# First layer norm: statistics, mean/variance and rstd kept for one group instead of all tiles, with a smaller first load of x

A Trainium2 kernel in raw Bass, reviewed for correctness before it was run.

## The reference

~~~python
import numpy as np
import jax
import jax.numpy as jnp
def _softmax(x, axis=-1):
    return jax.nn.softmax(x, axis=axis)
def _gelu(x):
    return jax.nn.gelu(x, approximate=True)
def _silu(x):
    return jax.nn.silu(x)
def _sigmoid(x):
    return jax.nn.sigmoid(x)
def _layernorm(x, axis=-1, eps=1e-05):
    m = jnp.mean(x, axis=axis, keepdims=True)
    v = jnp.var(x, axis=axis, keepdims=True)
    return (x - m) / jnp.sqrt(v + eps)
def _scatter_add(tgt, idx, src, axis=0):
    return tgt.at[idx].add(src)
def _segment_sum(src, seg, n):
    return jax.ops.segment_sum(src, seg, n)
kernel_name = 'mk_flamingo_gated_d1_seqx_r8_5c1ed3'
def setup_inputs(seed: int=0):
    np.random.seed(seed)
    _w = jnp.asarray
    def _rec_inputs():
        import jax
        import jax.numpy as jnp
        _rk = jax.random.key(seed)
        x = -0.0002928 + 1 * jax.random.normal(jax.random.fold_in(_rk, 1), (32, 128, 128), jnp.float32)
        _lenS = 128 - jax.random.randint(jax.random.fold_in(_rk, 7), (32,), 0, max(1, 128 // 4) + 1, jnp.int32)
        _lenS2 = 128 - jax.random.randint(jax.random.fold_in(_rk, 8), (32,), 0, max(1, 128 // 4) + 1, jnp.int32)
        _ctx_1024P = jax.random.normal(jax.random.fold_in(_rk, 11), (32, 16, 128), jnp.float32)
        _ctx_1024c = jax.random.dirichlet(jax.random.fold_in(_rk, 511), 0.3 * jnp.ones((16,), jnp.float32), (32, 128))
        _ctx_1024t = jnp.einsum('bsk,bkd->bsd', _ctx_1024c, _ctx_1024P)
        _ctx_1024t = _ctx_1024t * jax.lax.rsqrt(jnp.mean(jnp.square(_ctx_1024t)) + 1e-12) * 0.953939
        ctx_1024 = -1.39393e-06 + 0.999914 * (_ctx_1024t + 0.3 * jax.random.normal(jax.random.fold_in(_rk, 611), (32, 128, 128), jnp.float32))
        _validS = jnp.arange(128)[None, :] < _lenS[:, None]
        _validS2 = jnp.arange(128)[None, :] < _lenS2[:, None]
        _causal = jnp.tril(jnp.ones((128, 128), dtype=bool))
        mask_BxSxS2_bk1 = jnp.broadcast_to(_validS2[:, None, :], (32, 128, 128))
        _g = jax.random.normal(jax.random.fold_in(_rk, 9001), (2, 1), jnp.float32)
        _g = jnp.sign(_g) * jnp.maximum(jnp.abs(_g), 1.0) + (_g == 0) * 1.0
        g_xattn = _g[0]
        g_ffn = _g[1]
        return (x, ctx_1024, mask_BxSxS2_bk1, g_xattn, g_ffn)
    x, ctx_1024, mask_BxSxS2_bk1, g_xattn, g_ffn = _rec_inputs()
    def _L0_xattn_setup():
        import jax, jax.numpy as jnp
        import numpy as np
        B, S, D, H = (2, 256, 128, 16)
        HD = D // H
        def _split_heads(x):
            b, s, _ = x.shape
            return x.reshape(b, s, H, HD).transpose(0, 2, 1, 3)
        key = jax.random.key(seed)
        ks = jax.random.split(key, 12)
        scale = 1.0 / np.sqrt(D)
        inp = {'query': jax.random.normal(ks[0], (B, S, D), jnp.float32), 'key': jax.random.normal(ks[1], (B, S, D), jnp.float32), 'value': jax.random.normal(ks[2], (B, S, D), jnp.float32), 'mask': jnp.broadcast_to(jnp.triu(jnp.ones((S, S), jnp.bool_), k=1), (B, S, S)), 'Wq': jax.random.normal(ks[3], (D, D), jnp.float32) * scale, 'bq': jnp.zeros((D,), jnp.float32), 'Wk': jax.random.normal(ks[4], (D, D), jnp.float32) * scale, 'bk': jnp.zeros((D,), jnp.float32), 'Wv': jax.random.normal(ks[5], (D, D), jnp.float32) * scale, 'bv': jnp.zeros((D,), jnp.float32), 'Wo': jax.random.normal(ks[6], (D, D), jnp.float32) * scale, 'bo': jnp.zeros((D,), jnp.float32)}
        return inp
    _L0_xattn_all = _L0_xattn_setup()
    _L0_xattn_in = {k: v for k, v in _L0_xattn_all.items() if k in ('Wq', 'bq', 'Wk', 'bk', 'Wv', 'bv', 'Wo', 'bo')}
    del _L0_xattn_all
    def _L0_ffn_setup():
        import jax, jax.numpy as jnp
        import numpy as np
        MAX_THRESHOLD = 0.125
        key = jax.random.key(seed)
        ks = jax.random.split(key, 5)
        B, S, D, FF, E = (2, 256, 128, 512, 8)
        sd = 1.0 / np.sqrt(D)
        sf = 1.0 / np.sqrt(FF)
        return {'inputs': jax.random.normal(ks[0], (B, S, D), dtype=jnp.float32), 'Wg': jax.random.normal(ks[1], (D, E), dtype=jnp.float32) * sd, 'bg': jnp.zeros((E,), dtype=jnp.float32), 'Wt': jax.random.normal(ks[2], (D, 1), dtype=jnp.float32) * sd, 'bt': jnp.zeros((1,), dtype=jnp.float32), 'W1': jax.random.normal(ks[3], (E, D, FF), dtype=jnp.float32) * sd, 'b1': jnp.zeros((E, FF), dtype=jnp.float32), 'W2': jax.random.normal(ks[4], (E, FF, D), dtype=jnp.float32) * sf, 'b2': jnp.zeros((E, D), dtype=jnp.float32)}
    _L0_ffn_all = _L0_ffn_setup()
    _L0_ffn_in = {k: v for k, v in _L0_ffn_all.items() if k in ('Wg', 'bg', 'Wt', 'bt', 'W1', 'b1', 'W2', 'b2')}
    del _L0_ffn_all
    return {'x': x, 'ctx_1024': ctx_1024, 'mask_BxSxS2_bk1': mask_BxSxS2_bk1, 'g_xattn': g_xattn, 'g_ffn': g_ffn, 'L0_xattn_Wq': _L0_xattn_in['Wq'], 'L0_xattn_bq': _L0_xattn_in['bq'], 'L0_xattn_Wk': _L0_xattn_in['Wk'], 'L0_xattn_bk': _L0_xattn_in['bk'], 'L0_xattn_Wv': _L0_xattn_in['Wv'], 'L0_xattn_bv': _L0_xattn_in['bv'], 'L0_xattn_Wo': _L0_xattn_in['Wo'], 'L0_xattn_bo': _L0_xattn_in['bo'], 'L0_ffn_Wg': _L0_ffn_in['Wg'], 'L0_ffn_bg': _L0_ffn_in['bg'], 'L0_ffn_Wt': _L0_ffn_in['Wt'], 'L0_ffn_bt': _L0_ffn_in['bt'], 'L0_ffn_W1': _L0_ffn_in['W1'], 'L0_ffn_b1': _L0_ffn_in['b1'], 'L0_ffn_W2': _L0_ffn_in['W2'], 'L0_ffn_b2': _L0_ffn_in['b2']}
def reference(x, ctx_1024, mask_BxSxS2_bk1, g_xattn, g_ffn, L0_xattn_Wq, L0_xattn_bq, L0_xattn_Wk, L0_xattn_bk, L0_xattn_Wv, L0_xattn_bv, L0_xattn_Wo, L0_xattn_bo, L0_ffn_Wg, L0_ffn_bg, L0_ffn_Wt, L0_ffn_bt, L0_ffn_W1, L0_ffn_b1, L0_ffn_W2, L0_ffn_b2):
    import jax
    import jax.numpy as jnp
    def _L0_xattn_ref(query, key, value, mask, Wq, bq, Wk, bk, Wv, bv, Wo, bo):
        import jax, jax.numpy as jnp
        import numpy as np
        B, S, D, H = (2, 256, 128, 16)
        HD = D // H
        def _split_heads(x):
            b, s, _ = x.shape
            return x.reshape(b, s, H, HD).transpose(0, 2, 1, 3)
        q = _split_heads(query @ Wq.T + bq)
        k = _split_heads(key @ Wk.T + bk)
        v = _split_heads(value @ Wv.T + bv)
        scores = jnp.einsum('bhqd,bhkd->bhqk', q, k) / jnp.sqrt(jnp.float32(HD))
        scores = jnp.where(mask[:, None, :, :], jnp.finfo(scores.dtype).min, scores)
        attn = jax.nn.softmax(scores, axis=-1)
        ctx = jnp.einsum('bhqk,bhkd->bhqd', attn, v)
        merged = ctx.transpose(0, 2, 1, 3).reshape(query.shape[0], -1, D)
        out = merged @ Wo.T + bo
        return out
    def _L0_ffn_ref(inputs, Wg, bg, Wt, bt, W1, b1, W2, b2):
        import jax, jax.numpy as jnp
        import numpy as np
        MAX_THRESHOLD = 0.125
        x = inputs.reshape(-1, inputs.shape[-1])
        gate = jax.nn.softmax(x @ Wg + bg, axis=-1)
        thr = jax.nn.sigmoid(x @ Wt + bt) * MAX_THRESHOLD
        adapted = gate - thr
        mask = (adapted >= 0).astype(x.dtype)
        w = adapted * mask
        s = jnp.sum(w, axis=-1, keepdims=True)
        s = jnp.where(s == 0, jnp.ones_like(s), s)
        w = w / s
        h = jax.nn.gelu(jnp.einsum('td,edf->etf', x, W1) + b1[:, None, :])
        eo = jnp.einsum('etf,efd->etd', h, W2) + b2[:, None, :]
        out = jnp.einsum('te,etd->td', w, eo)
        return out.reshape(inputs.shape)
    x = x + jnp.tanh(g_xattn[0]) * _L0_xattn_ref(_layernorm(x, axis=-1), ctx_1024, ctx_1024, mask_BxSxS2_bk1, L0_xattn_Wq, L0_xattn_bq, L0_xattn_Wk, L0_xattn_bk, L0_xattn_Wv, L0_xattn_bv, L0_xattn_Wo, L0_xattn_bo)
    x = x + jnp.tanh(g_ffn[0]) * _L0_ffn_ref(_layernorm(x, axis=-1), L0_ffn_Wg, L0_ffn_bg, L0_ffn_Wt, L0_ffn_bt, L0_ffn_W1, L0_ffn_b1, L0_ffn_W2, L0_ffn_b2)
    return x
_drawn_inputs = setup_inputs
def setup_inputs(seed=0):
    import zlib
    import numpy as np
    out = dict(_drawn_inputs(seed))
    spreads = {'L0_xattn_bq': (0.0, 0.363),
     'L0_xattn_bk': (0.0, 0.8),
     'L0_xattn_bv': (0.0, 0.1),
     'L0_xattn_bo': (0.0, 0.1),
     'L0_ffn_bg': (0.0, 0.365),
     'L0_ffn_b1': (0.0, 0.1),
     'L0_ffn_b2': (0.0, 0.1)}
    factors = {}
    for name, (base, spread) in spreads.items():
        noise = np.random.default_rng([zlib.crc32(name.encode()), seed]).standard_normal(out[name].shape)
        drawn = base * np.exp(spread * noise) if base else spread * noise
        out[name] = jnp.asarray(drawn.astype(out[name].dtype))
    for name, factor in factors.items():
        out[name] = (out[name] * factor).astype(out[name].dtype)
    return out
~~~

## The kernel before

This version passed the check below.

Parts that the change does not touch are left out, as marked.

~~~python
from contextlib import ExitStack
import concourse.bass as bass
from concourse import mybir
F32 = mybir.dt.float32
F32R = mybir.dt.float32r
BF16 = mybir.dt.bfloat16
U8 = mybir.dt.uint8
I32 = mybir.dt.int32
ALU = mybir.AluOpType
ACT = mybir.ActivationFunctionType
AX = mybir.AxisListType
P = 128
B, S, D = 32, 128, 128
H, HD = 16, 8
E, FF = 8, 512
TOK = B * S
GB = 2
GT = GB * S
NG = B // GB
SLABS, ROWS = 4, 4
COMBOS = 4
FC = FF // P
CH = E * FC
BT = 512
NB = TOK // BT
TPB = BT // P
LAG = 4
HBUF = 8
WBUF = 4
NGATE = E + 1
EPS = 1e-5
SCALE = float(HD) ** -0.5
MASKED = -(2.0 ** 126)
MAX_THRESHOLD = 0.125
NW = 2 * E
BANKS = [["p45", "inputs", "x2T", "p01"],
         ["p67", "max0", "p23"],
         ["v", "heads", "merged", "gate", "wo"]]
AHEAD = {"p45": 1, "p67": 1, "v": 1, "inputs": 2, "x2T": -1, "max0": 1, "heads": 0,
         "p01": 2, "merged": 0, "p23": 2, "gate": -1, "wo": 0}
FIRST, LAST = -3, NG
STEADY = (2, NG - 3)
def bank_of(what):
    return [what in order for order in BANKS].index(True)
def fills(what, it):
    order = BANKS[bank_of(what)]
    at = order.index(what)
    counts = [AHEAD[w] + (1 if k <= at else 0) for k, w in enumerate(order)]
    if isinstance(it, int):
        return sum(min(max(it + c, 0), NG) for c in counts)
    return it * len(order) + sum(counts)
def group_at(it, ahead):
    if isinstance(it, int):
        g = it + ahead
        return g if 0 <= g < NG else None
    return it + ahead
def gated_block(nc, a):
# ... lines 58 to 60 left out
    with ctx:
        def sb(name, shape, dt, stack=ctx):
            return stack.enter_context(nc.sbuf_tensor(name, shape, dt))
        def sem(name):
            return ctx.enter_context(nc.semaphore(name))
        x_all = sb("x_all", [P, B, D], F32)
        x2_high = sb("x2_high", [P, TOK], F32R)
        x2_low = sb("x2_low", [P, TOK], F32R)
# ... lines 69 to 85 left out
        ctx_sb = sa("ctx_sb", [P, GB, D], F32)
        xn = sa("xn", [P, GB, D], F32)
        inT_high = sa("inT_high", [P, 2 * GT], F32R)
        inT_low = sa("inT_low", [P, 2 * GT], F32R)
# ... lines 90 to 93 left out
        masked_ident = sa("masked_ident", [P, P], BF16)
        wqk_raw = probs[:, 0, 0:2 * SLABS * P]
        wv_raw = probs[:, 1, 0:P]
        wqk_high = sa("wqk_high", [P, 2 * SLABS * P], F32R)
        wqk_low = sa("wqk_low", [P, 2 * SLABS * P], F32R)
        wv_high = sa("wv_high", [P, P], F32R)
        wv_low = sa("wv_low", [P, P], F32R)
        wo_sb = sa("wo_sb", [P, P], F32)
        bqk = sa("bqk", [P, 2 * SLABS], F32)
        bqk_low = sa("bqk_low", [P, 2 * SLABS], F32)
        low_rows = sa("low_rows_sb", [P, 2 * SLABS], F32)
        bv_row = sa("bv_row", [P, P], F32)
        bo_row = sa("bo_row", [P, P], F32)
        bg_row = sa("bg_row", [P, NGATE], F32)
        wg_sb = sa("wg_sb", [P, NGATE], F32)
        stats = sa("stats", [P, B, 6], F32)
        mean_var = sa("mean_var", [P, B, 2], F32)
        rstd = sa("rstd", [P, B], F32)
        power = sa("power", [P, B], F32)
        neg_max = sa("neg_max", [P, GB, H], F32)
        max_parts = sa("max_parts", [P, GB, 2 * H], F32R)
        maxT = sa("maxT", [2 * H, GT], F32R)
        headsT = sa("headsT", [P, GB, 2 * P], F32)
        sums_r = sa("sums_r", [P, GB * H], F32)
        merged = sa("merged", [P, GB * H, HD], F32)
        mergedT = sa("mergedT", [P, GT], F32)
        x_biased = sa("x_biased", [P, GB, D], F32)
        stats2 = sa("stats2", [P, GB, 6], F32)
        mean_var2 = sa("mean_var2", [P, GB, 2], F32)
        rstd2 = sa("rstd2", [P, GB], F32)
        x2n = sa("x2n", [P, GB, D], F32)
        x2T = sa("x2T_sb", [P, GT], F32)
        w_raw = sa("w_raw", [P, 512], F32)
# ... lines 127 to 144 left out
        scores = psum_a.enter_context(nc.psum_tensor("scores", [P, 4, 512], F32))
        misc = psum_a.enter_context(nc.psum_tensor("misc", [P, 3, 512], F32))
        heads = psum_a.enter_context(nc.psum_tensor("heads", [P, GB, GT], F32))
        psum_a.close()
        psum_b = ExitStack()
        ps_h = psum_b.enter_context(nc.psum_tensor("ps_h", [P, 4, BT], F32))
        ps_t = psum_b.enter_context(nc.psum_tensor("ps_t", [P, 2, TPB, D], F32))
        ps_y = psum_b.enter_context(nc.psum_tensor("ps_y", [P, 2, BT], F32))
        psum_b.close()
        w_dram = nc.dram_tensor("w_scratch", (E, NB, TPB, P), F32)
        x_in = sem("x_in")
        x_more_in = sem("x_more_in")
        x_rest_in = sem("x_rest_in")
        waited = sem("waited")
# ... lines 159 to 166 left out
        qk_w_done = sem("qk_w_done")
        ln1_stats = sem("ln1_stats")
        ln1_aggr = sem("ln1_aggr")
        ln1_pool = sem("ln1_pool")
        ln1_done = sem("ln1_done")
        pad_done = sem("pad_done")
        xn_scaled = sem("xn_scaled")
        xn_done = sem("xn_done")
        high_done = sem("high_done")
        part_done = sem("part_done")
# ... lines 177 to 226 left out
        N_WTS_EARLY = 7 * 16
        N_WTS = 7 * 16
# ... lines 229 to 236 left out
        def misc_wait_free(eng, what, it):
            k = bank_of(what)
            n = fills(what, it)
            if not (isinstance(n, int) and n == 1):
                eng.wait_ge(misc_read[k], n - 1)
        def wait_count(eng, s, n):
            if not (isinstance(n, int) and n <= 0):
                eng.wait_ge(s, n)
        def fill_of(group, b, s):
# ... lines 246 to 251 left out
            for it in range(STEADY[1], LAST + 1):
                body(it)
        def wait_spare_loads(eng):
            eng.wait_ge(ctx_in, 16 * NG)
            eng.wait_ge(mask_in, 16 * NG)
            eng.wait_ge(w_in, 16 * NG)
        def loop_b(eng, body):
            body(0)
            body(1)
            with eng.Fori(2, NB) as g:
                body(g)
        @block.sync
        def _(sp):
            ctx_v = a["ctx"].rearrange("(g b p) d -> g p b d", p=P, b=GB)
            mask_v = a["mask"].rearrange("(g b) q k -> g q b k", b=GB)
            sp.dma_start(x_all[:, 0:2 * GB, :], a["x"][0:2 * GB * S, :].rearrange("(b p) d -> p b d", p=P)).then_inc(x_in, 16)
            sp.dma_start(ident[:], a["ident"]).then_inc(wts_early_in, 16)
            sp.dma_start(ctx_sb[:], ctx_v[0]).then_inc(ctx_in, 16)
            sp.dma_start(wqk_raw[:, SLABS * P:], a["wqk"][:, SLABS * P:]).then_inc(wts_early_in, 16)
            sp.dma_start(wqk_raw[:, 0:SLABS * P], a["wqk"][:, 0:SLABS * P]).then_inc(wts_early_in, 16)
            sp.dma_start(bqk[:], a["bqk"]).then_inc(wts_early_in, 16)
            sp.dma_start(low_rows[:], a["low_rows"]).then_inc(wts_early_in, 16)
            sp.dma_start(wv_raw, a["wvT"]).then_inc(wts_early_in, 16)
            sp.dma_start(gates[:], a["g"].partition_broadcast(P)).then_inc(wts_early_in, 16)
            sp.dma_start(mask_words[:], mask_v[0]).then_inc(mask_in, 16)
            sp.dma_start(x_all[:, 2 * GB:4 * GB, :], a["x"][2 * GB * S:4 * GB * S, :].rearrange("(b p) d -> p b d", p=P)).then_inc(x_more_in, 16)
            sp.dma_start(bv_row[:], a["bv"].partition_broadcast(P)).then_inc(wts_in, 16)
            sp.dma_start(bo_row[:], a["bo"].partition_broadcast(P)).then_inc(wts_in, 16)
            sp.dma_start(wo_sb[:], a["woT"]).then_inc(wts_in, 16)
            sp.dma_start(wg_sb[:], a["wg"]).then_inc(wts_in, 16)
            sp.dma_start(bg_row[:], a["bg"].partition_broadcast(P)).then_inc(wts_in, 16)
            sp.dma_start(b1_sb[:], a["b1"]).then_inc(wts_in, 16)
            sp.dma_start(b2_sb[:], a["b2"]).then_inc(wts_in, 16)
            sp.dma_start(w_raw[:], a["w_ffn"][0]).then_inc(w_in, 16)
            sp.dma_start(x_all[:, 4 * GB:, :], a["x"][4 * GB * S:, :].rearrange("(b p) d -> p b d", p=P)).then_inc(x_rest_in, 16)
            def max_rows(b):
                sp.dma_start(q_masked[24:26, :, :, b * S:(b + 1) * S].rearrange("p s r q -> p (s r) q").bitcast(F32),
                             maxT[:, b * S:(b + 1) * S].bitcast(F32)).then_inc(max_in[b], 16)
            def body(it):
                if (g := group_at(it, 0)) is not None:
                    sp.wait_ge(maxT1_done, g + 1)
                    settle(sp)
                    max_rows(1)
                if (g := group_at(it, 1)) is not None:
# ... lines 296 to 298 left out
                    settle(sp)
                    if isinstance(g, int) and g == 0:
                        sp.wait_ge(pad_done, 2)
                    else:
                        sp.wait_ge(scoresN_full[1], fill_of(g - 1, GB - 1, SLABS - 1))
                        settle(sp)
                    for r in range(ROWS):
                        rows = slice(32 * r, 32 * r + 32)
                        sp.dma_start(k_masked[rows, :, r, :].bitcast(F32), k_stack[rows, :, :].bitcast(F32)).then_inc(km_in, 16)
                if (g := group_at(it, 3)) is not None and not (isinstance(g, int) and g == 0):
                    misc_wait_full(sp, "inputs", it)
                    settle(sp)
                    sp.dma_start(ctx_sb[:], ctx_v[g] if isinstance(g, int) else ctx_v[bass.ds(g, 1)]).then_inc(ctx_in, 16)
                if (g := group_at(it, 1)) is not None:
                    misc_wait_read(sp, "p45", it)
                    settle(sp)
                    misc_wait_read(sp, "p67", it)
                    settle(sp)
                    if not (isinstance(g, int) and g == 0):
                        sp.wait_ge(scoresT_full[1], fill_of(g - 1, GB - 1, SLABS - 1))
                        settle(sp)
                    for r in range(ROWS):
                        rows = slice(32 * r, 32 * r + 24)
                        sp.dma_start(q_masked[rows, :, r, :].bitcast(F32), q_stack[rows, :, :].bitcast(F32)).then_inc(qm_in, 16)
                    sp.dma_start(k_cur[:].bitcast(F32), k_stack[:].bitcast(F32)).then_inc(kcur_in, 16)
                    misc_wait_read(sp, "max0", it)
                    settle(sp)
                    max_rows(0)
                if (g := group_at(it, 2)) is not None and not (isinstance(g, int) and g == 0):
                    sp.wait_ge(masknxt_done, g)
                    settle(sp)
                    sp.wait_ge(maskcur_done, g)
                    settle(sp)
                    sp.dma_start(mask_words[:], mask_v[g] if isinstance(g, int) else mask_v[bass.ds(g, 1)]).then_inc(mask_in, 16)
                    sp.wait_ge(wsplit_done, g)
                    settle(sp)
                    sp.dma_start(w_raw[:], a["w_ffn"][g] if isinstance(g, int) else a["w_ffn"][bass.ds(g, 1)]).then_inc(w_in, 16)
            loop(sp, body)
            out_v = a["out"].rearrange("(g t p) d -> g p t d", p=P, t=TPB)
# ... lines 338 to 342 left out
            def body_b(g):
                for e in range(E):
                    wait_count(sp, weighted_done, g * E + (e - WBUF + 1))
                    settle(sp)
                    sp.dma_start(w_row[:, e % WBUF, :],
                                 w_dram[e, bass.ds(g, 1), :, :].rearrange("g t p -> g (t p)").partition_broadcast(P)).then_inc(wrow_in[e % WBUF], 16)
                    if e == WBUF and not (isinstance(g, int) and g == 0):
                        sp.wait_ge(t_read, g)
                        settle(sp)
                        sp.dma_start(out_v[bass.ds(g - 1, 1)].rearrange("g p t d -> (g p) t d"), y_out[:]).then_inc(y_stored, 16)
            loop_b(sp, body_b)
            sp.wait_ge(t_read, NB)
            settle(sp)
            sp.dma_start(out_v[NB - 1], y_out[:]).then_inc(y_stored, 16)
            sp.wait_ge(y_stored, 16 * NB)
        @block.gpsimd
        def _(pool):
            nc.gpsimd.memset(power[:], -0.5).then_inc(const_pool, 1)
            nc.gpsimd.memset(v_pad[:], 0.0).then_inc(const_pool, 1)
            pool.wait_ge(const_pool, 2)
            vv = v_pad[:].rearrange("p b (hh o) c -> p (b hh) o c", o=2)
            nc.gpsimd.memset(vv[:, :, 0, 8:16], 1.0).then_inc(const_pool, 1)
            nc.gpsimd.memset(vv[:, :, 1, 24:32], 1.0).then_inc(const_pool, 1)
            nc.gpsimd.memset(k_masked[:].bitcast(F32), 0.0).then_inc(pad_done, 1)
            def first_norm(cols, tiles, done):
                pool.wait_ge(ln1_aggr, tiles)
                settle(pool)
                nc.gpsimd.tensor_scalar(rstd[:, cols], mean_var[:, cols, 1], EPS, 1.0, ALU.add, ALU.mult).then_inc(ln1_pool, 1)
                pool.wait_ge(ln1_pool, done - 1)
                settle(pool)
                n = 2 * GB if isinstance(cols, slice) else GB
                nc.gpsimd.tensor_tensor(rstd[:, cols], rstd[:, cols], power[:, 0:n], ALU.pow).then_inc(ln1_pool, 1)
                pool.wait_ge(ln1_pool, done)
                settle(pool)
            first_norm(slice(0, 2 * GB), 2 * GB, 2)
            for b in range(GB):
                nc.gpsimd.tensor_scalar(xn[:, b, :], x_all[:, b, :], mean_var[:, b, 0:1], rstd[:, b:b + 1],
                                        ALU.subtract, ALU.mult).then_inc(xn_done, 1)
            pool.wait_ge(wts_in, N_WTS)
            pool.wait_ge(qk_w_done, 1)
            nc.gpsimd.tensor_scalar(bo_row[:], bo_row[:], tanh_g[:, 0:1], 0.0, ALU.mult, ALU.add).then_inc(const_pool, 1)
            def body(it):
                if (g := group_at(it, 1)) is not None:
                    pool.wait_ge(w_in, 16 * g + 16)
                    settle(pool)
                    nc.gpsimd.tensor_copy(w_high[:, bass.ds(g, 1), :], w_raw[:]).then_inc(wsplit_high, 1)
                    if not (isinstance(g, int) and g == 0):
                        pool.wait_ge(scoresN_full[1], fill_of(g - 1, GB - 1, SLABS - 1))
                        settle(pool)
                    pool.wait_ge(mask_in, 16 * g + 16)
                    settle(pool)
                    nc.gpsimd.tensor_copy(mask_nxt[:], mask_words[:].bitcast(U8)).then_inc(masknxt_done, 1)
                if (g := group_at(it, -1)) is not None:
                    pool.wait_ge(var2_done, g + 1)
                    settle(pool)
                    nc.gpsimd.tensor_tensor(rstd2[:], rstd2[:], power[:, 0:GB], ALU.pow).then_inc(rstd2_done, 1)
                if (g := group_at(it, 1)) is not None:
                    pool.wait_ge(wsplit_high, g + 1)
                    settle(pool)
                    nc.gpsimd.tensor_tensor(w_low[:, bass.ds(g, 1), :], w_raw[:],
                                            w_high[:, bass.ds(g, 1), :].bitcast(F32), ALU.subtract).then_inc(wsplit_done, 1)
                    if not (isinstance(g, int) and g == 0):
                        pool.wait_ge(scoresT_full[1], fill_of(g - 1, GB - 1, SLABS - 1))
                        settle(pool)
                    nc.gpsimd.tensor_copy(mask_cur[:], mask_words[:].bitcast(U8)).then_inc(maskcur_done, 1)
                if (g := group_at(it, -1)) is not None:
                    pool.wait_ge(x2high_done, g + 1)
                    settle(pool)
                    nc.gpsimd.tensor_tensor(x2_low[:, bass.ds(g * GT, GT)], x2T[:],
                                            x2_high[:, bass.ds(g * GT, GT)].bitcast(F32), ALU.subtract).then_inc(x2low_done, 1)
                if (g := group_at(it, 3)) is not None and not (isinstance(g, int) and g == 0):
                    ts = bass.ds(g * GB, GB)
                    if not (isinstance(g, int) and g == 1):
                        first_norm(ts, g * GB + GB, 2 * g)
                    misc_wait_full(pool, "inputs", it)
                    settle(pool)
                    nc.gpsimd.tensor_tensor(xn[:], x_all[:, ts, :], mean_var[:, ts, 0:1].to_broadcast([P, GB, D]),
                                            ALU.subtract).then_inc(xn_scaled, 1)
                    pool.wait_ge(xn_scaled, g)
                    settle(pool)
                    nc.gpsimd.tensor_tensor(xn[:], xn[:], rstd[:, ts].unsqueeze(2).to_broadcast([P, GB, D]),
                                            ALU.mult).then_inc(xn_done, GB)
                if (g := group_at(it, 0)) is not None:
                    if not (isinstance(g, int) and g == 0):
                        misc_wait_read(pool, "wo", it - 1)
                        settle(pool)
                    nc.gpsimd.tensor_tensor(x_biased[:], x_all[:, bass.ds(g * GB, GB), :],
                                            bo_row[:].unsqueeze(1).to_broadcast([P, GB, D]), ALU.add).then_inc(biased_done, 1)
            pool.wait_ge(const_pool, 5)
            loop(pool, body)
            wait_spare_loads(pool)
            pool.wait_ge(x2high_done, NG)
            def body_b(g):
                for e in range(1, E):
                    pool.wait_ge(weighted_done, g * E + (e + 1))
                    if e > 1:
                        pool.wait_ge(added, g * (E - 1) + (e - 1))
                    nc.gpsimd.tensor_tensor(yT[:], yT[:], weighted[:, e % 2, :], ALU.add).then_inc(added, 1)
            loop_b(pool, body_b)
        @block.scalar
        def _(act):
# ... lines 444 to 455 left out
            def body(it):
                def parts(i, g):
                    what = f"p{i}{i + 1}"
                    misc_wait_full(act, what, it)
                    if i >= SLABS:
                        misc_wait_read(act, f"p{i - 4}{i - 3}", it - 1)
                    elif not (isinstance(g, int) and g == 0):
                        misc_wait_read(act, f"p{i + 4}{i + 5}", it)
                    for k in range(2):
# ... lines 465 to 481 left out
                if (g := group_at(it, -1)) is not None:
# ... lines 483 to 485 left out
                    misc_wait_read(act, "x2T", it)
                    nc.scalar.activation(x2_high[:, bass.ds(g * GT, GT)], x2T[:], ACT.Copy).then_inc(x2high_done, 1)
                if (g := group_at(it, 0)) is not None:
                    act.wait_ge(pv_done[1], g * GB + GB)
# ... lines 490 to 494 left out
                if (g := group_at(it, 2)) is not None:
                    if isinstance(g, int) and g == 0:
                        act.wait_ge(bias_low_done, 1)
                    parts(0, g)
# ... lines 499 to 517 left out
            act.wait_ge(wts_in, N_WTS)
            def body_b(g):
                for j in range(CH):
                    act.wait_ge(h_full, g * CH + (j + 1))
                    wait_count(act, low2_done, g * CH + (j - HBUF + 1))
                    nc.scalar.activation(h_sb[:, j % HBUF, :], ps_h[:, j % 4, :], ACT.Gelu_apprx_tanh,
                                         bias=b1_sb[:, j:j + 1]).then_inc(h_done, 1)
                    if j % 2 == 0:
                        wait_count(act, w2_done, g * CH + (j - HBUF + 1))
                        nc.scalar.activation(h_high[:, j % HBUF, :], ps_h[:, j % 4, :], ACT.Gelu_apprx_tanh,
                                             bias=b1_sb[:, j:j + 1]).then_inc(high_even, 1)
            loop_b(act, body_b)
        @block.vector
        def _(dve):
            dve.wait_ge(x_in, 16)
            for t in range(2 * GB):
                nc.vector.bn_stats(stats[:, t, :], x_all[:, t, :]).then_inc(ln1_stats, 1)
            for t in range(2 * GB):
                dve.wait_ge(ln1_stats, t + 1)
                nc.vector.bn_aggr(mean_var[:, t, :], stats[:, t, :]).then_inc(ln1_aggr, 1)
            nc.vector.memset(q_masked[:].bitcast(F32), 0.0).then_inc(pad_done, 1)
            dve.wait_ge(wts_early_in, N_WTS_EARLY)
            nc.vector.tensor_tensor(bqk_low[:], bqk[:], low_rows[:], ALU.mult).then_inc(bias_low_done, 1)
            dve.wait_ge(qk_w_done, 4)
            nc.vector.tensor_tensor(wqk_low[:], wqk_raw, wqk_high[:].bitcast(F32), ALU.subtract).then_inc(qk_w_done, 1)
            nc.vector.tensor_tensor(wv_low[:], wv_raw, wv_high[:].bitcast(F32), ALU.subtract).then_inc(qk_w_done, 1)
            def max_slab(group, b, s):
                dve.wait_ge(scoresN_full[s % 2], fill_of(group, b, s))
                nc.vector.tensor_reduce(neg_max[:, b, ROWS * s:ROWS * s + ROWS],
                                        scores[:, 2 + s % 2, :].rearrange("p (r k) -> p r k", k=S),
                                        AX.X, ALU.max, negate=True).then_inc(scoresN_read[s % 2], 1)
            def max_split(group, b):
                for u in range(2):
                    dve.wait_ge(scoresN_read[u], fill_of(group, b, SLABS - 1))
                nc.vector.tensor_copy(max_parts[:, b, 0:H], neg_max[:, b, :]).then_inc(maxhigh_done[b], 1)
                dve.wait_ge(maxhigh_done[b], group + 1)
                nc.vector.tensor_tensor(max_parts[:, b, H:2 * H], neg_max[:, b, :], max_parts[:, b, 0:H].bitcast(F32),
                                        ALU.subtract).then_inc(max_done[b], 1)
            def body(it):
                def stacks(i, g):
                    k = bank_of(f"p{i}{i + 1}")
                    dve.wait_ge(part_done, g * (2 * SLABS) + (i + 2))
                    if i < SLABS:
                        wait_count(dve, km_in, g * (ROWS * 16))
                        wait_count(dve, kcur_in, g * 16)
                    else:
                        wait_count(dve, qm_in, g * (ROWS * 16))
                    for j in (i, i + 1):
                        dst = (k_stack if j < SLABS else q_stack)[:, j % SLABS, :]
                        ins = nc.vector.scalar_tensor_tensor(dst, misc[:, k, (j - i) * GT:(j - i + 1) * GT], bqk[:, j:j + 1],
                                                             part[:, j % 4, :].bitcast(F32), ALU.add, ALU.subtract)
                    ins.then_inc(misc_read[k], 1)
                if (g := group_at(it, 1)) is not None:
                    stacks(2, g)
                if (g := group_at(it, -1)) is not None:
                    misc_wait_full(dve, "wo", it - 1)
                    dve.wait_ge(biased_done, g + 1)
                    nc.vector.scalar_tensor_tensor(x_all[:, bass.ds(g * GB, GB), :].rearrange("p b d -> p (b d)"),
                                                   misc[:, bank_of("wo"), 0:GT], tanh_g[:, 0:1], x_biased[:].rearrange("p b d -> p (b d)"),
                                                   ALU.mult, ALU.add).then_inc(misc_read[bank_of("wo")], 1)
                if (g := group_at(it, 3)) is not None and not (isinstance(g, int) and g < 2):
                    if isinstance(g, int) and g == 2:
                        dve.wait_ge(x_more_in, 16)
                    elif isinstance(g, int) and g == 4:
                        dve.wait_ge(x_rest_in, 16)
                    for b in range(GB):
                        t = bass.ds(g * GB + b, 1)
                        nc.vector.bn_stats(stats[:, t, :].rearrange("p b d -> p (b d)"), x_all[:, t, :].rearrange("p b d -> p (b d)")).then_inc(ln1_stats, 1)
                    for b in range(GB):
                        t = bass.ds(g * GB + b, 1)
                        dve.wait_ge(ln1_stats, g * GB + (b + 1))
                        settle(dve)
                        nc.vector.bn_aggr(mean_var[:, t, :].rearrange("p b d -> p (b d)"), stats[:, t, :].rearrange("p b d -> p (b d)")).then_inc(ln1_aggr, 1)
                if (g := group_at(it, 1)) is not None:
                    stacks(4, g)
                if (g := group_at(it, -1)) is not None:
                    misc_wait_read(dve, "wo", it - 1)
                    settle(dve)
                    for b in range(GB):
                        nc.vector.bn_stats(stats2[:, b, :], x_all[:, bass.ds(g * GB + b, 1), :].rearrange("p b d -> p (b d)")).then_inc(stats2_done, 1)
                    second_norm_var(g)
                if (g := group_at(it, 1)) is not None:
                    stacks(6, g)
                if (g := group_at(it, 2)) is not None:
                    dve.wait_ge(high_done, g + 1)
                    nc.vector.tensor_tensor(inT_low[:], misc[:, bank_of("inputs"), :], inT_high[:].bitcast(F32),
                                            ALU.subtract).then_inc(misc_read[bank_of("inputs")], 1)
                if (g := group_at(it, -1)) is not None:
                    for b in range(GB):
                        dve.wait_ge(rstd2_done, g + 1)
                        settle(dve)
                        t = bass.ds(g * GB + b, 1)
                        nc.vector.tensor_scalar(x2n[:, b, :], x_all[:, t, :].rearrange("p b d -> p (b d)"),
                                                mean_var2[:, b, 0:1], rstd2[:, b:b + 1], ALU.subtract, ALU.mult).then_inc(x2n_done, 1)
                if (g := group_at(it, 1)) is not None:
                    for s in range(SLABS):
                        max_slab(g, 0, s)
                    max_split(g, 0)
                    if isinstance(g, int) and g == 0:
                        dve.wait_ge(wts_in, N_WTS)
                        dve.wait_ge(const_pool, 4)
                    else:
                        dve.wait_ge(pv_done[1], g * GB)
                    misc_wait_full(dve, "v", it)
                    for b in range(GB):
                        dst = bass.AP(v_pad, b * H * 32, [[GB * H * 32, P], [64, H // 2], [48, 2], [1, HD]])
                        ins = nc.vector.tensor_tensor(dst, misc[:, bank_of("v"), b * D:(b + 1) * D].rearrange("p (h o d) -> p h o d", o=2, d=HD),
                                                      bv_row[:].rearrange("p (h o d) -> p h o d", o=2, d=HD), ALU.add)
                    ins.then_inc(misc_read[bank_of("v")], 1)
                    max_slab(g, 1, 0)
                    max_slab(g, 1, 1)
                if (g := group_at(it, 0)) is not None:
                    misc_wait_full(dve, "heads", it)
                    hv = misc[:, bank_of("heads"), :].rearrange("p (bh c) -> p bh c", c=16)
                    nc.vector.reciprocal(sums_r[:].unsqueeze(2), hv[:, :, 8:9]).then_inc(recip_done, 1)
                    dve.wait_ge(recip_done, g + 1)
                    nc.vector.tensor_tensor(merged[:], hv[:, :, 0:HD], sums_r[:].unsqueeze(2).to_broadcast([P, GB * H, HD]),
                                            ALU.mult).then_inc(misc_read[bank_of("heads")], 1)
                if (g := group_at(it, 1)) is not None:
                    max_slab(g, 1, 2)
                    max_slab(g, 1, 3)
                    max_split(g, 1)
                if (g := group_at(it, -1)) is not None:
                    misc_wait_full(dve, "gate", it)
                    nc.vector.tensor_tensor(logits[:, bass.ds(g * GB, GB), :],
                                            misc[:, bank_of("gate"), 0:GB * NGATE].rearrange("p (b e) -> p b e", e=NGATE),
                                            bg_row[:].unsqueeze(1).to_broadcast([P, GB, NGATE]), ALU.add).then_inc(misc_read[bank_of("gate")], 1)
                if (g := group_at(it, 2)) is not None:
                    stacks(0, g)
            def second_norm_var(prv):
                for b in range(GB):
                    dve.wait_ge(stats2_done, prv * GB + (b + 1))
                    settle(dve)
                    nc.vector.bn_aggr(mean_var2[:, b, :], stats2[:, b, :]).then_inc(aggr2_done, 1)
                dve.wait_ge(aggr2_done, prv * GB + GB)
                nc.vector.tensor_scalar(rstd2[:], mean_var2[:, :, 1], EPS, None, ALU.add).then_inc(var2_done, 1)
            loop(dve, body)
            steps = [0]
# ... lines 656 to 660 left out
            V = nc.vector
            misc_wait_read(dve, "gate", NG)
            step(V.tensor_reduce(g_max[:], logits[:, :, 0:E], AX.X, ALU.max))
            step(V.tensor_tensor(g_exp[:], logits[:, :, 0:E], g_max[:].unsqueeze(2).to_broadcast(wide), ALU.subtract))
            dve.wait_ge(g_act, 2)
            step(V.tensor_reduce(g_sum[:], g_exp[:], AX.X, ALU.add))
            step(V.reciprocal(g_sum[:], g_sum[:]))
            step(V.tensor_tensor(g_exp[:], g_exp[:], g_sum[:].unsqueeze(2).to_broadcast(wide), ALU.mult))
            step(V.tensor_scalar(g_thr[:], g_thr[:], 1.0 / MAX_THRESHOLD, 1.0 / MAX_THRESHOLD, ALU.mult, ALU.add))
            step(V.reciprocal(g_thr[:], g_thr[:]))
            step(V.tensor_tensor(g_exp[:], g_exp[:], g_thr[:].unsqueeze(2).to_broadcast(wide), ALU.subtract))
            step(V.tensor_scalar(g_exp[:], g_exp[:], 0.0, None, ALU.max))
            step(V.tensor_reduce(g_sum[:], g_exp[:], AX.X, ALU.add))
            step(V.tensor_scalar(g_max[:], g_sum[:], 0.0, None, ALU.is_equal))
            step(V.tensor_tensor(g_sum[:], g_sum[:], g_max[:], ALU.add))
            step(V.reciprocal(g_sum[:], g_sum[:]))
            step(V.tensor_scalar(g_sum[:], g_sum[:], tanh_g[:, 1:2], None, ALU.mult))
            step(V.tensor_tensor(g_exp[:], g_exp[:], g_sum[:].unsqueeze(2).to_broadcast(wide), ALU.mult))
            wait_spare_loads(dve)
            def finish(g):
                dve.wait_ge(t_full, g + 1)
                wait_count(dve, y_stored, g * 16)
                V.tensor_tensor(y_out[:], ps_t[:, 0, :, :], x_all[:, bass.ds(g * TPB, TPB), :], ALU.add).then_inc(t_read, 1)
            def combine(g, e):
                dve.wait_ge(w2_done, g * CH + FC * (e + 1))
# ... lines 686 to 693 left out
                V.scalar_tensor_tensor(dst, ps_y[:, e % 2, :], b2_sb[:, e:e + 1], w_row[:, e % WBUF, :],
                                       ALU.add, ALU.mult).then_inc(weighted_done, 1)
            def body_b(g):
                def high(j):
# ... lines 698 to 700 left out
                def low(j):
                    dve.wait_ge(high_odd if j % 2 else high_even, g * (CH // 2) + (j // 2 + 1))
                    V.tensor_tensor(h_low[:, j % HBUF, :], h_sb[:, j % HBUF, :], h_high[:, j % HBUF, :].bitcast(F32),
                                    ALU.subtract).then_inc(low2_done, 1)
# ... lines 705 to 717 left out
        def _(pe):
            mm = nc.tensor.matmul
            def body(it):
# ... lines 721 to 758 left out
                if (g := group_at(it, 2)) is not None:
                    pe.wait_ge(ctx_in, g * 16 + 16)
                    pe.wait_ge(xn_done, g * GB + GB)
                    turn("inputs", lambda b: ctx_sb[:, b, :] if b < GB else xn[:, b - GB, :], 2 * GB)
                if (g := group_at(it, 0)) is not None:
# ... lines 764 to 872 left out
            def second(g, j):
                e, f = divmod(j, FC)
                if f == 0:
                    wait_count(pe, weighted_done, g * E + (e - 1) if e >= 2 else g * E)
                pe.wait_ge(high_odd if j % 2 else high_even, g * (CH // 2) + (j // 2 + 1))
                pe.wait_ge(low2_done, g * CH + (j + 1))
                dst = ps_y[:, e % 2, :]
                cols = slice(f * P, (f + 1) * P)
                mm(dst, w_high[:, E + e, cols], h_high[:, j % HBUF, :], start=(f == 0), stop=False)
                mm(dst, w_high[:, E + e, cols], h_low[:, j % HBUF, :], start=False, stop=False)
                mm(dst, w_low[:, E + e, cols], h_high[:, j % HBUF, :], start=False, stop=(f == FC - 1)).then_inc(w2_done, 1)
            def untranspose(g):
                pe.wait_ge(added, (g + 1) * (E - 1))
# ... lines 886 to 889 left out
            def body_b(g):
                for j in range(CH):
                    e, f = divmod(j, FC)
                    wait_count(pe, h_done, g * CH + (j - 3) if j >= 4 else g * CH)
                    if j % 2 == 0:
                        wait_count(pe, high_even, g * (CH // 2) + (j - 4) // 2 + 1 if j >= 4 else g * (CH // 2))
                    dst = ps_h[:, j % 4, :]
                    cols = slice(f * P, (f + 1) * P)
                    xh, xl = x2_high[:, bass.ds(g * BT, BT)], x2_low[:, bass.ds(g * BT, BT)]
                    mm(dst, w_high[:, e, cols], xh, start=True, stop=False)
                    mm(dst, w_high[:, e, cols], xl, start=False, stop=False)
                    mm(dst, w_low[:, e, cols], xh, start=False, stop=True).then_inc(h_full, 1)
                    if j == 2 and not (isinstance(g, int) and g == 0):
                        untranspose(g - 1)
# ... lines 904 to 909 left out
def kernel(**inputs):
# ... lines 911 to 955 left out
    for name, arr in arrays.items():
        arr = np.ascontiguousarray(arr)
        feed[f"in_{name}"] = arr
        aps[name] = nc.dram_tensor(f"in_{name}", arr.shape, mybir.dt.from_np(arr.dtype), kind="ExternalInput").ap()
    aps["out"] = nc.dram_tensor("out_y", (TOK, D), F32, kind="ExternalOutput").ap()
# ... lines 961 to 964 left out
~~~

## The change

The first layer norm now keeps its statistics, mean/variance and rstd for one group of two tiles, where it kept them for all 32 tiles. The first load of x shrinks to group 0, so the vector engine can start sooner; groups 1 to 3 arrive with the second load. Group 1 joins the regular path of the loop, and `first_norm(g)` serves every group with the same counts. A wait on `xn_done` on the vector engine lets the small buffers be reused.

~~~diff
--- before.py
+++ after.py
@@ -105,11 +105,11 @@
         bv_row = sa("bv_row", [P, P], F32)
         bo_row = sa("bo_row", [P, P], F32)
         bg_row = sa("bg_row", [P, NGATE], F32)
         wg_sb = sa("wg_sb", [P, NGATE], F32)
-        stats = sa("stats", [P, B, 6], F32)
-        mean_var = sa("mean_var", [P, B, 2], F32)
-        rstd = sa("rstd", [P, B], F32)
+        stats = sa("stats", [P, GB, 6], F32)
+        mean_var = sa("mean_var", [P, GB, 2], F32)
+        rstd = sa("rstd", [P, GB], F32)
         power = sa("power", [P, B], F32)
         neg_max = sa("neg_max", [P, GB, H], F32)
         max_parts = sa("max_parts", [P, GB, 2 * H], F32R)
         maxT = sa("maxT", [2 * H, GT], F32R)
@@ -263,9 +263,9 @@
         @block.sync
         def _(sp):
             ctx_v = a["ctx"].rearrange("(g b p) d -> g p b d", p=P, b=GB)
             mask_v = a["mask"].rearrange("(g b) q k -> g q b k", b=GB)
-            sp.dma_start(x_all[:, 0:2 * GB, :], a["x"][0:2 * GB * S, :].rearrange("(b p) d -> p b d", p=P)).then_inc(x_in, 16)
+            sp.dma_start(x_all[:, 0:GB, :], a["x"][0:GB * S, :].rearrange("(b p) d -> p b d", p=P)).then_inc(x_in, 16)
             sp.dma_start(ident[:], a["ident"]).then_inc(wts_early_in, 16)
             sp.dma_start(ctx_sb[:], ctx_v[0]).then_inc(ctx_in, 16)
             sp.dma_start(wqk_raw[:, SLABS * P:], a["wqk"][:, SLABS * P:]).then_inc(wts_early_in, 16)
             sp.dma_start(wqk_raw[:, 0:SLABS * P], a["wqk"][:, 0:SLABS * P]).then_inc(wts_early_in, 16)
@@ -273,9 +273,9 @@
             sp.dma_start(low_rows[:], a["low_rows"]).then_inc(wts_early_in, 16)
             sp.dma_start(wv_raw, a["wvT"]).then_inc(wts_early_in, 16)
             sp.dma_start(gates[:], a["g"].partition_broadcast(P)).then_inc(wts_early_in, 16)
             sp.dma_start(mask_words[:], mask_v[0]).then_inc(mask_in, 16)
-            sp.dma_start(x_all[:, 2 * GB:4 * GB, :], a["x"][2 * GB * S:4 * GB * S, :].rearrange("(b p) d -> p b d", p=P)).then_inc(x_more_in, 16)
+            sp.dma_start(x_all[:, GB:4 * GB, :], a["x"][GB * S:4 * GB * S, :].rearrange("(b p) d -> p b d", p=P)).then_inc(x_more_in, 16)
             sp.dma_start(bv_row[:], a["bv"].partition_broadcast(P)).then_inc(wts_in, 16)
             sp.dma_start(bo_row[:], a["bo"].partition_broadcast(P)).then_inc(wts_in, 16)
             sp.dma_start(wo_sb[:], a["woT"]).then_inc(wts_in, 16)
             sp.dma_start(wg_sb[:], a["wg"]).then_inc(wts_in, 16)
@@ -363,19 +363,18 @@
             vv = v_pad[:].rearrange("p b (hh o) c -> p (b hh) o c", o=2)
             nc.gpsimd.memset(vv[:, :, 0, 8:16], 1.0).then_inc(const_pool, 1)
             nc.gpsimd.memset(vv[:, :, 1, 24:32], 1.0).then_inc(const_pool, 1)
             nc.gpsimd.memset(k_masked[:].bitcast(F32), 0.0).then_inc(pad_done, 1)
-            def first_norm(cols, tiles, done):
-                pool.wait_ge(ln1_aggr, tiles)
+            def first_norm(g):
+                pool.wait_ge(ln1_aggr, g * GB + GB)
                 settle(pool)
-                nc.gpsimd.tensor_scalar(rstd[:, cols], mean_var[:, cols, 1], EPS, 1.0, ALU.add, ALU.mult).then_inc(ln1_pool, 1)
-                pool.wait_ge(ln1_pool, done - 1)
+                nc.gpsimd.tensor_scalar(rstd[:], mean_var[:, :, 1], EPS, 1.0, ALU.add, ALU.mult).then_inc(ln1_pool, 1)
+                pool.wait_ge(ln1_pool, 2 * g + 1)
                 settle(pool)
-                n = 2 * GB if isinstance(cols, slice) else GB
-                nc.gpsimd.tensor_tensor(rstd[:, cols], rstd[:, cols], power[:, 0:n], ALU.pow).then_inc(ln1_pool, 1)
-                pool.wait_ge(ln1_pool, done)
+                nc.gpsimd.tensor_tensor(rstd[:], rstd[:], power[:, 0:GB], ALU.pow).then_inc(ln1_pool, 1)
+                pool.wait_ge(ln1_pool, 2 * g + 2)
                 settle(pool)
-            first_norm(slice(0, 2 * GB), 2 * GB, 2)
+            first_norm(0)
             for b in range(GB):
                 nc.gpsimd.tensor_scalar(xn[:, b, :], x_all[:, b, :], mean_var[:, b, 0:1], rstd[:, b:b + 1],
                                         ALU.subtract, ALU.mult).then_inc(xn_done, 1)
             pool.wait_ge(wts_in, N_WTS)
@@ -411,17 +410,16 @@
                     nc.gpsimd.tensor_tensor(x2_low[:, bass.ds(g * GT, GT)], x2T[:],
                                             x2_high[:, bass.ds(g * GT, GT)].bitcast(F32), ALU.subtract).then_inc(x2low_done, 1)
                 if (g := group_at(it, 3)) is not None and not (isinstance(g, int) and g == 0):
                     ts = bass.ds(g * GB, GB)
-                    if not (isinstance(g, int) and g == 1):
-                        first_norm(ts, g * GB + GB, 2 * g)
+                    first_norm(g)
                     misc_wait_full(pool, "inputs", it)
                     settle(pool)
-                    nc.gpsimd.tensor_tensor(xn[:], x_all[:, ts, :], mean_var[:, ts, 0:1].to_broadcast([P, GB, D]),
+                    nc.gpsimd.tensor_tensor(xn[:], x_all[:, ts, :], mean_var[:, :, 0:1].to_broadcast([P, GB, D]),
                                             ALU.subtract).then_inc(xn_scaled, 1)
                     pool.wait_ge(xn_scaled, g)
                     settle(pool)
-                    nc.gpsimd.tensor_tensor(xn[:], xn[:], rstd[:, ts].unsqueeze(2).to_broadcast([P, GB, D]),
+                    nc.gpsimd.tensor_tensor(xn[:], xn[:], rstd[:].unsqueeze(2).to_broadcast([P, GB, D]),
                                             ALU.mult).then_inc(xn_done, GB)
                 if (g := group_at(it, 0)) is not None:
                     if not (isinstance(g, int) and g == 0):
                         misc_wait_read(pool, "wo", it - 1)
@@ -529,11 +527,11 @@
             loop_b(act, body_b)
         @block.vector
         def _(dve):
             dve.wait_ge(x_in, 16)
-            for t in range(2 * GB):
+            for t in range(GB):
                 nc.vector.bn_stats(stats[:, t, :], x_all[:, t, :]).then_inc(ln1_stats, 1)
-            for t in range(2 * GB):
+            for t in range(GB):
                 dve.wait_ge(ln1_stats, t + 1)
                 nc.vector.bn_aggr(mean_var[:, t, :], stats[:, t, :]).then_inc(ln1_aggr, 1)
             nc.vector.memset(q_masked[:].bitcast(F32), 0.0).then_inc(pad_done, 1)
             dve.wait_ge(wts_early_in, N_WTS_EARLY)
@@ -574,21 +572,22 @@
                     dve.wait_ge(biased_done, g + 1)
                     nc.vector.scalar_tensor_tensor(x_all[:, bass.ds(g * GB, GB), :].rearrange("p b d -> p (b d)"),
                                                    misc[:, bank_of("wo"), 0:GT], tanh_g[:, 0:1], x_biased[:].rearrange("p b d -> p (b d)"),
                                                    ALU.mult, ALU.add).then_inc(misc_read[bank_of("wo")], 1)
-                if (g := group_at(it, 3)) is not None and not (isinstance(g, int) and g < 2):
-                    if isinstance(g, int) and g == 2:
+                if (g := group_at(it, 3)) is not None and not (isinstance(g, int) and g == 0):
+                    if isinstance(g, int) and g == 1:
                         dve.wait_ge(x_more_in, 16)
                     elif isinstance(g, int) and g == 4:
                         dve.wait_ge(x_rest_in, 16)
                     for b in range(GB):
                         t = bass.ds(g * GB + b, 1)
-                        nc.vector.bn_stats(stats[:, t, :].rearrange("p b d -> p (b d)"), x_all[:, t, :].rearrange("p b d -> p (b d)")).then_inc(ln1_stats, 1)
+                        nc.vector.bn_stats(stats[:, b, :], x_all[:, t, :].rearrange("p b d -> p (b d)")).then_inc(ln1_stats, 1)
+                    dve.wait_ge(xn_done, g * GB)
+                    settle(dve)
                     for b in range(GB):
-                        t = bass.ds(g * GB + b, 1)
                         dve.wait_ge(ln1_stats, g * GB + (b + 1))
                         settle(dve)
-                        nc.vector.bn_aggr(mean_var[:, t, :].rearrange("p b d -> p (b d)"), stats[:, t, :].rearrange("p b d -> p (b d)")).then_inc(ln1_aggr, 1)
+                        nc.vector.bn_aggr(mean_var[:, b, :], stats[:, b, :]).then_inc(ln1_aggr, 1)
                 if (g := group_at(it, 1)) is not None:
                     stacks(4, g)
                 if (g := group_at(it, -1)) is not None:
                     misc_wait_read(dve, "wo", it - 1)
~~~

## The check

The check is the build for the chip, then a run in the instruction-level simulator with its race detector on. The run must end, and the outputs must be finite and agree with the reference within bounds. The ways it can end:

A. it passes
B. a data race: two accesses to the same memory (SBUF, PSUM or DRAM) that nothing orders, a PSUM bank conflict among them
C. a semaphore race: a wait that different increments can meet, or an increment or clear that is not ordered with a wait and can change what the wait sees
D. deadlock or hang: instructions wait on each other for ever, whether the build finds the cycle, the simulator stops, or the run times out
E. NaN or inf turns up in an output or on the way
F. wrong values: finite, but they differ from the reference by more than the check allows
G. a read of memory that was never written or still holds another tile's data, or an access out of bounds
H. the build refuses the kernel: no space, an operand or instruction that the hardware rules do not allow, or a check of the builder such as low-precision accumulation
I. the chip stops the program with an error

## The review, before the run

**`mean_var` (written by DVE, read by Pool).** The last Pool reader for group g-1 is the subtraction into `xn`. It precedes the multiply that raises `xn_done`. DVE now runs `dve.wait_ge(xn_done, g * GB)` before `bn_aggr` overwrites the buffer. Group 0 gives two increments of 1 and each later group gives `GB`, so the value 2g means exactly that groups 0 to g-1 are finished. Safe.

**`rstd` (Pool only).** The rewrite for group g follows `pool.wait_ge(ln1_aggr, g * GB + GB)`. Those increments come after DVE's `xn_done` wait, so the earlier reads of `rstd` are complete by semaphore, not only by Pool program order. The Trainium skill's GPSIMD page says consecutive Pool instructions do not order the eight cores against each other, though here each core meets only its own partitions. The in-place `pow` is fenced by `2 * g + 1` and `2 * g + 2`.

**`stats` (DVE only).** The new `bn_stats` stands before the `xn_done` wait, so it overwrites what the previous group's `bn_aggr` read.
- Write after write is covered, because DVE waited on `ln1_stats` before each `bn_aggr`.
- Write after read is covered by semaphores from `it` = 1. `biased_done` comes from a Pool instruction that follows `first_norm`, which waited on `ln1_aggr`.
- The Trainium skill's VectorE page says the next op does not start until the pipe empties, which is enough when the read is the older access. The hazard that page measured is read after write, and the `ln1_stats` waits cover that.

This is the place that deserves the least trust, since a detector that wants a semaphore for a same-engine write after read would report it.

**Counts.**
- `ln1_stats` and `ln1_aggr` are 2 after the prologue and 2g+2 after group g. The waits ask for `g * GB + (b + 1)` and `g * GB + GB`.
- `ln1_pool` is 2 after group 0 and rises by 2 per group.
- `xn_scaled` rises once per g ≥ 1 and is awaited at g.
- Groups 1 to 4 run as static trips (`it` = -2 to 1), groups 5 to 15 in the loop, and `it` = 13 gives no group. All agree.

**Deadlock.** The new edge is DVE waiting for Pool's previous trip.
- At `it` = -2 it needs only Pool's prologue, which needs `ln1_aggr` 2 from DVE's prologue.
- At `it` = -1 it needs 4. Pool needs `ln1_aggr` 4 and the first "inputs" fill, which uses group 0 and an empty bank.
- At `it` = 0 it needs 6. Pool needs the fill of group 1's inputs. DVE has already passed `stacks(2, 1)`, which could not finish without that fill.
- From `it` = 1, DVE has already waited on `biased_done` for a Pool instruction issued after the `xn` multiply in question, so the wait adds nothing.

No cycle is found.

**Loads of x.** Tiles 0–1 come under `x_in`, tiles 2–7 under `x_more_in`, and the rest under `x_rest_in`. DVE waits at g == 1 and g == 4, both static trips. Pool's reads of `x_all` inherit these waits through `ln1_aggr`. No tile is read before its load.

**Shapes and build.** `mean_var[:, :, 1]` is [P, 2], matching `rstd[:]` and `power[:, 0:GB]`. Both broadcasts give [P, 2, 128]. `stats[:, b, :]` is a static slice of 6, the form the prologue already used. `2 * g + 1` is the same kind of loop expression as before.

**Memory layout.** The attention-phase buffers shrink by about 1 KB per partition, so expert-phase buffers that share the space may overlay different neighbours. `wait_spare_loads`, `x2high_done` and the matmul chain appear to order the phases whatever the addresses are. The allocations are partly out of sight, so a small doubt remains.

**Numerics.** The arithmetic and operand order per tile are unchanged; only group 1's `rstd` is computed in a separate call.

Chances: A 0.78, B 0.11, C 0.02, D 0.04, E 0.01, F 0.02, G 0.01, H 0.01, I 0.00

Forecast: A

## The result

The version failed with a data race.

~~~text
RaceCondition: Single-core race (core 0)
WRITE(stats) without proper synchronization with prior op READ(stats) which is DVE instruction #3, but this WRITE is only synchronized with DVE instructions through #2.
Prior Instruction I-1759 : DVE BNStatsAggregate wait:S[ln1_stats]>=1 out=[dt.float32@mean_var_set:[[4, 128], [1, 2]]] in=[dt.float32@stats_set:[[12, 128], [1, 6]]]  update:S[ln1_aggr]++1
Current Instruction I-1769 : DVE BNStats wait:S[x_more_in]>=16 out=[dt.float32@stats_set:[[12, 128], [1, 6]]] in=[dt.float32@x_all_set+256:[[4096, 128], [1, 128]]]  update:S[ln1_stats]++1
~~~

## The repair

A later version passed the same check. Against the failing version:

~~~diff
--- before.py
+++ after.py
@@ -572,18 +572,20 @@
                     dve.wait_ge(biased_done, g + 1)
                     nc.vector.scalar_tensor_tensor(x_all[:, bass.ds(g * GB, GB), :].rearrange("p b d -> p (b d)"),
                                                    misc[:, bank_of("wo"), 0:GT], tanh_g[:, 0:1], x_biased[:].rearrange("p b d -> p (b d)"),
                                                    ALU.mult, ALU.add).then_inc(misc_read[bank_of("wo")], 1)
                 if (g := group_at(it, 3)) is not None and not (isinstance(g, int) and g == 0):
                     if isinstance(g, int) and g == 1:
                         dve.wait_ge(x_more_in, 16)
                     elif isinstance(g, int) and g == 4:
                         dve.wait_ge(x_rest_in, 16)
+                    dve.wait_ge(ln1_aggr, g * GB)
+                    settle(dve)
                     for b in range(GB):
                         t = bass.ds(g * GB + b, 1)
                         nc.vector.bn_stats(stats[:, b, :], x_all[:, t, :].rearrange("p b d -> p (b d)")).then_inc(ln1_stats, 1)
                     dve.wait_ge(xn_done, g * GB)
                     settle(dve)
                     for b in range(GB):
                         dve.wait_ge(ln1_stats, g * GB + (b + 1))
                         settle(dve)
                         nc.vector.bn_aggr(mean_var[:, b, :], stats[:, b, :]).then_inc(ln1_aggr, 1)
~~~

## Why

**The lines.** The change shrinks `stats` from `[P, B, 6]` to `[P, GB, 6]`. Before, each of the 32 tiles had its own six columns, so no `bn_stats` wrote columns that an earlier `bn_aggr` had read. Now `nc.vector.bn_stats(stats[:, b, :], ...)` writes the same two slots for every group. Nothing was added before it to order that write after the previous group's `bn_aggr`.

**The order of events.** The vector engine's prologue issues `bn_stats` for tiles 0 and 1 (instructions #1 and #2), then `bn_aggr` for tiles 0 and 1 (#3 and #4). The message's prior instruction is a BNStatsAggregate with `wait:S[ln1_stats]>=1` that reads `stats` at offset 0, so it is #3, tile 0.

The current instruction waits `S[x_more_in]>=16` and reads `x_all` at offset 256. With 128 elements per tile that is tile 2, so g = 1 and b = 0, in trip `it` = -2. It writes `stats` at offset 0, the bytes that #3 read.

**Why "through #2".** The strongest statement the vector engine has made about its own progress is the second prologue wait on `ln1_stats`, with value 2, which covers #1 and #2. The later prologue waits shown are `wts_early_in` and `qk_w_done`, and neither follows from `ln1_aggr`. The body at `it` = -2 issues nothing on this engine before the g = 1 block. No wait by the vector engine on `ln1_aggr` exists in the code shown.

The added `dve.wait_ge(xn_done, g * GB)` would order the accesses indirectly. Pool raises `xn_done` to 2 only after `first_norm(0)` has waited for `ln1_aggr` 2. But that wait stands after the `bn_stats` loop. It protects `mean_var` and comes too late for `stats`.

**The repair.** The whole repair is `dve.wait_ge(ln1_aggr, g * GB)` with `settle(dve)`, placed before the `bn_stats` loop. `ln1_aggr` is raised only by `bn_aggr`, `GB` times per group. The value 2g therefore means that every aggregate of groups 0 to g-1 has completed, including both reads of the slots about to be written. For g = 1 the wait asks for 2, which is #3 and #4.

It adds no deadlock, because all those increments come from instructions earlier in the same queue. It supplies a real completion order and does not hide the access from the detector. The rest of the change stays as it was, so the smaller x load, `first_norm(g)` and the reuse of `mean_var` and `rstd` did not cause this failure.

Moving the `xn_done` wait above the `bn_stats` loop should also order the two, at the price of a later start for `bn_stats` (not run).

**Not settled.** The run stopped at the first race. It does not show whether g = 2 and g = 3 would also have been reported, since some waits that could cover them depend on lines left out. The body of `settle` is not shown either, so its part in the repair cannot be judged apart from the wait.

## On a chip

Harm on a chip looks unlikely at the reported spot: the read and the write are on one engine, whose queue the Trainium skill's TensorE page (HAM clock gate) calls strict FIFO, and the code puts #4, a memset and three `tensor_tensor` instructions between them. No skill page measures a write after a read between two instructions of this engine, so this is an inference from instruction order, and later trips were not examined on a chip.

## The review in hindsight

The review found the exact place. It wrote "For g = 1, 2 and 3 only DVE's in-order queue separates the two" and called it the spot deserving least trust, yet forecast A and gave B 0.11.

The step that went wrong is "the next op does not start until the pipe empties, which is enough when the read is the older access". That answers for the chip, while the check runs a race detector. The review named the chance that the detector wants a semaphore there, but the forecast rested, without support, on its accepting program order on one engine for a write after a read. The cited VectorE page also says a next op that is not held starts earlier, which the review left out.

The code offered a comparison. The second norm reuses `stats2` in the same way, and there the vector engine itself waits with `dve.wait_ge(aggr2_done, prv * GB + GB)`. No such wait on `ln1_aggr` existed for `stats`; listing the waits on that counter would have shown only Pool waiting for it.

The counts, the `mean_var` and `rstd` reasoning, the load order and the absence of deadlock agree with the repaired version passing.

## What to carry to other kernels

When a buffer that compute instructions read and write, with one slot per item, is cut to a few reused slots, each write to a slot after its first use becomes a write after an old read and needs a completion wait or an explicit drain, even when both are on the same engine. For each reused slot, find the semaphore that its last reader raises and check that the next writer has waited on it, directly or through another engine, before the write. A wait placed a few lines later for a neighbouring buffer does not count. This simulator's race detector did not accept the vector engine's program order in its place.
